# Separate row-major q operand for the relative-position matmuls, with single-buffered per-half reloads and q_sb halved per head group

A Trainium2 kernel in raw Bass, reviewed for correctness before it was run.

## The reference

~~~python
import numpy as np
import jax
import jax.numpy as jnp
def _softmax(x, axis=-1):
    return jax.nn.softmax(x, axis=axis)
def _gelu(x):
    return jax.nn.gelu(x, approximate=True)
def _silu(x):
    return jax.nn.silu(x)
def _sigmoid(x):
    return jax.nn.sigmoid(x)
def _layernorm(x, axis=-1, eps=1e-05):
    m = jnp.mean(x, axis=axis, keepdims=True)
    v = jnp.var(x, axis=axis, keepdims=True)
    return (x - m) / jnp.sqrt(v + eps)
def _scatter_add(tgt, idx, src, axis=0):
    return tgt.at[idx].add(src)
def _segment_sum(src, seg, n):
    return jax.ops.segment_sum(src, seg, n)
kernel_name = 'mk_sandwich_d1_jaxref_r8_26acef'
def setup_inputs(seed: int=0):
    np.random.seed(seed)
    _w = jnp.asarray
    def _L0_attn_setup():
        import jax, jax.numpy as jnp
        import numpy as np
        B, S, E, H, P = (2, 256, 128, 16, 256)
        HD = E // H
        key = jax.random.key(seed)
        ks = jax.random.split(key, 10)
        std = E ** (-0.5)
        x = jax.random.normal(ks[0], (B, S, E), jnp.float32)
        Wq = jax.random.normal(ks[1], (E, E), jnp.float32) * std
        Wk = jax.random.normal(ks[2], (E, E), jnp.float32) * std
        Wv = jax.random.normal(ks[3], (E, E), jnp.float32) * std
        Wo = jax.random.normal(ks[4], (E, E), jnp.float32) * std
        rel_key = jax.random.normal(ks[5], (P, HD), jnp.float32) * 0.02
        z = jnp.zeros((E,), jnp.float32)
        return {'x': x, 'Wq': Wq, 'bq': z, 'Wk': Wk, 'bk': z, 'Wv': Wv, 'bv': z, 'Wo': Wo, 'bo': z, 'rel_key': rel_key}
    _L0_attn_in = _L0_attn_setup()
    def _L0_ffn_setup():
        import jax, jax.numpy as jnp
        import numpy as np
        D_IN, D_HID = (128, 512)
        def _ternary(key, shape):
            return jax.random.randint(key, shape, -1, 2).astype(jnp.float32)
        def _tlin(x, w, s):
            return jnp.einsum('bsi,oi->bso', x, w) * s
        key = jax.random.key(seed)
        ks = jax.random.split(key, 12)
        inv = lambda fan: 1.0 / np.sqrt(fan).astype(np.float32)
        return {'x': jax.random.normal(ks[0], (4, 256, D_IN), dtype=jnp.float32), 'w1_w': _ternary(ks[1], (D_HID, D_IN)), 'w1_s': jax.random.uniform(ks[2], (D_HID,), dtype=jnp.float32) * inv(D_IN), 'w2_w': _ternary(ks[3], (D_HID, D_IN)), 'w2_s': jax.random.uniform(ks[4], (D_HID,), dtype=jnp.float32) * inv(D_IN), 'h1_w': _ternary(ks[5], (D_HID, D_HID)), 'h1_s': jax.random.uniform(ks[6], (D_HID,), dtype=jnp.float32) * inv(D_HID), 'h2_w': _ternary(ks[7], (D_HID, D_HID)), 'h2_s': jax.random.uniform(ks[8], (D_HID,), dtype=jnp.float32) * inv(D_HID), 'w3_w': _ternary(ks[9], (D_IN, D_HID)), 'w3_s': jax.random.uniform(ks[10], (D_IN,), dtype=jnp.float32) * inv(D_HID)}
    _L0_ffn_in = _L0_ffn_setup()
    _d = {'L0_attn_x': _L0_attn_in['x'], 'L0_attn_Wq': _L0_attn_in['Wq'], 'L0_attn_bq': _L0_attn_in['bq'], 'L0_attn_Wk': _L0_attn_in['Wk'], 'L0_attn_bk': _L0_attn_in['bk'], 'L0_attn_Wv': _L0_attn_in['Wv'], 'L0_attn_bv': _L0_attn_in['bv'], 'L0_attn_Wo': _L0_attn_in['Wo'], 'L0_attn_bo': _L0_attn_in['bo'], 'L0_attn_rel_key': _L0_attn_in['rel_key'], 'L0_ffn_w1_w': _L0_ffn_in['w1_w'], 'L0_ffn_w1_s': _L0_ffn_in['w1_s'], 'L0_ffn_w2_w': _L0_ffn_in['w2_w'], 'L0_ffn_w2_s': _L0_ffn_in['w2_s'], 'L0_ffn_h1_w': _L0_ffn_in['h1_w'], 'L0_ffn_h1_s': _L0_ffn_in['h1_s'], 'L0_ffn_h2_w': _L0_ffn_in['h2_w'], 'L0_ffn_h2_s': _L0_ffn_in['h2_s'], 'L0_ffn_w3_w': _L0_ffn_in['w3_w'], 'L0_ffn_w3_s': _L0_ffn_in['w3_s']}
    _x0 = _d['L0_attn_x']
    _d['L0_attn_x'] = jax.random.normal(jax.random.fold_in(jax.random.key(seed), 1), (4, 1024, 128), dtype=_x0.dtype)
    del _x0
    return _d
def reference(L0_attn_x, L0_attn_Wq, L0_attn_bq, L0_attn_Wk, L0_attn_bk, L0_attn_Wv, L0_attn_bv, L0_attn_Wo, L0_attn_bo, L0_attn_rel_key, L0_ffn_w1_w, L0_ffn_w1_s, L0_ffn_w2_w, L0_ffn_w2_s, L0_ffn_h1_w, L0_ffn_h1_s, L0_ffn_h2_w, L0_ffn_h2_s, L0_ffn_w3_w, L0_ffn_w3_s):
    def _L0_attn_ref(x, Wq, bq, Wk, bk, Wv, bv, Wo, bo, rel_key):
        import jax, jax.numpy as jnp
        import numpy as np
        B, S, E, H, P = (2, 256, 128, 16, 256)
        HD = E // H
        b, s, e = x.shape
        p, hd = rel_key.shape
        h = e // hd
        scale = hd ** (-0.5)
        def split_heads(t):
            return t.reshape(b, s, h, hd).transpose(0, 2, 1, 3)
        q = split_heads(x @ Wq + bq)
        k = split_heads(x @ Wk + bk)
        v = split_heads(x @ Wv + bv)
        scores = jnp.einsum('bhid,bhjd->bhij', q, k)
        rel = jnp.einsum('bhid,pd->bhip', q, rel_key)
        i = jnp.arange(s)[:, None]
        j = jnp.arange(s)[None, :]
        rel_idx = jnp.clip(j - i + p - 1, 0, p - 1)
        bias = jnp.take_along_axis(rel, jnp.broadcast_to(rel_idx[None, None], (b, h, s, s)), axis=3)
        causal = j <= i
        logits = jnp.where(causal[None, None], (scores + bias) * scale, -jnp.inf)
        attn = jax.nn.softmax(logits, axis=-1)
        out = jnp.einsum('bhij,bhjd->bhid', attn, v)
        out = out.transpose(0, 2, 1, 3).reshape(b, s, e)
        return out @ Wo + bo
    def _L0_ffn_ref(x, w1_w, w1_s, w2_w, w2_s, h1_w, h1_s, h2_w, h2_s, w3_w, w3_s):
        import jax, jax.numpy as jnp
        import numpy as np
        D_IN, D_HID = (128, 512)
        def _ternary(key, shape):
            return jax.random.randint(key, shape, -1, 2).astype(jnp.float32)
        def _tlin(x, w, s):
            return jnp.einsum('bsi,oi->bso', x, w) * s
        h = jax.nn.silu(_tlin(x, w1_w, w1_s)) * _tlin(x, w2_w, w2_s)
        h = jax.nn.gelu(_tlin(h, h1_w, h1_s), approximate=False)
        h = jax.nn.gelu(_tlin(h, h2_w, h2_s), approximate=False)
        return _tlin(h, w3_w, w3_s)
    x = L0_attn_x
    x = x + _layernorm(_L0_attn_ref(_layernorm(x, axis=-1), L0_attn_Wq, L0_attn_bq, L0_attn_Wk, L0_attn_bk, L0_attn_Wv, L0_attn_bv, L0_attn_Wo, L0_attn_bo, L0_attn_rel_key), axis=-1)
    x = x + _layernorm(_L0_ffn_ref(_layernorm(x, axis=-1), L0_ffn_w1_w, L0_ffn_w1_s, L0_ffn_w2_w, L0_ffn_w2_s, L0_ffn_h1_w, L0_ffn_h1_s, L0_ffn_h2_w, L0_ffn_h2_s, L0_ffn_w3_w, L0_ffn_w3_s), axis=-1)
    return x
_drawn_inputs = setup_inputs
def setup_inputs(seed=0):
    import zlib
    import numpy as np
    out = dict(_drawn_inputs(seed))
    spreads = {'L0_attn_bq': (0.0, 0.1),
     'L0_attn_bk': (0.0, 0.8),
     'L0_attn_bv': (0.0, 0.1),
     'L0_attn_bo': (0.0, 0.1)}
    factors = {'L0_attn_rel_key': 7.261}
    for name, (base, spread) in spreads.items():
        noise = np.random.default_rng([zlib.crc32(name.encode()), seed]).standard_normal(out[name].shape)
        drawn = base * np.exp(spread * noise) if base else spread * noise
        out[name] = jnp.asarray(drawn.astype(out[name].dtype))
    for name, factor in factors.items():
        out[name] = (out[name] * factor).astype(out[name].dtype)
    return out
~~~

## The kernel before

This version passed the check below.

Parts that the change does not touch are left out, as marked.

~~~python
import concourse.bass as bass
from concourse import mybir
from contextlib import ExitStack
F32 = mybir.dt.float32
F32R = mybir.dt.float32r
BF16 = mybir.dt.bfloat16
ALU = mybir.AluOpType
ACT = mybir.ActivationFunctionType
AX = mybir.AxisListType
B, S, E = 4, 1024, 128
HD, H = 8, 16
P = 256
HID = 512
TOK = B * S
BLK = 128
NB = S // BLK
HG = 4
UNITS = B * H // HG
PARTS = 3
ROWS = PARTS * PARTS * HD
KROWS = 96
EPS = 1e-5
SCALE = float(HD) ** -0.5
LIMIT = 60.0 / SCALE
GAP = 32
MASKED = -1.0e30
PIECES = [
# ... lines 28 to 37 left out
EVEN = 5
NG = len(PIECES)
FAR = [2 * i for i in range(8)]
NEAR = [2 * i + 3 for i in range(8)]
EVENW, ODDW = 16, 7
EVENB = 8 * EVENW + 2
TCOLS = 4 * BLK
SLOTS = 3
SCOLS = 2 * TCOLS
PBUFS = 4
UH = 2 * HG
NU = B * H // UH
HPS = HG // 2
STEPS = 2 * NG * HPS
ESTEPS = 2 * EVEN * HPS
SETS = 2 * NG
QB = UH * NB
RCH = SCOLS // QB
FILL = BLK // RCH
MCH = 2
MASKS = FILL // MCH
BG = H // HG
DROW = B * H * S
DVROW = B * H * 32
FC = 512
NC = S // FC
NT = FC // 128
NZ = 4
HC = HID // 128
def is_first(u):
    return isinstance(u, int) and u == 0
def ap(handle, offset, dims):
    return bass.AP(handle, offset, dims)
# ... lines 71 to 80 left out
        build(nc, ctx, x, Wq, bq, Wk, bk, Wv, bv, Wo, bo, rel, w1, s1, w2, s2, h1, sh1, h2, sh2, w3, s3, out)
def build(nc, ctx, x, Wq, bq, Wk, bk, Wv, bv, Wo, bo, rel, w1, s1, w2, s2, h1, sh1, h2, sh2, w3, s3, out):
    def sb(name, shape, dt=F32, where=ctx):
        return where.enter_context(nc.sbuf_tensor(name, shape, dt))
    def ps(name, shape, where=ctx):
        return where.enter_context(nc.psum_tensor(name, shape, F32))
    def sem(name):
        return ctx.enter_context(nc.semaphore(name))
    q_dram = nc.dram_tensor("q_dram", [PARTS, HD, B * H, S], BF16, kind="Internal")
    k_dram = nc.dram_tensor("k_dram", [HD, PARTS, B * H, S], BF16, kind="Internal")
    m_dram = nc.dram_tensor("m_dram", [PARTS, B * H, S], BF16, kind="Internal")
    v_dram = nc.dram_tensor("v_dram", [128, NB, B * H, 32], F32, kind="Internal")
    g_dram = nc.dram_tensor("g_dram", [HD, PARTS, P], BF16, kind="Internal")
    gx_dram = nc.dram_tensor("gx_dram", [HD, 3], F32, kind="Internal")
    r_dram = nc.dram_tensor("r_dram", [NB, BLK, 4 * BLK], F32, kind="Internal")
    ident = sb("ident", [128, 128])
    rel_w = sb("rel_w", [KROWS, P + BLK], BF16)
    o_all = sb("o_all", [128, UNITS * NB * 32])
    wo_sb = sb("wo_sb", [128, 128])
# ... lines 100 to 102 left out
    WEIGHTS = [("w1", w1, HC, E), ("w2", w2, HC, E), ("h1", h1, HC, HID), ("h2", h2, HC, HID), ("w3", w3, 1, HID)]
    EARLY = ()
    wnat = [sb(f"{n}_nat", [128, rows, cols]) if w in EARLY else None for w, (n, _, rows, cols) in enumerate(WEIGHTS)]
    a_small = sem("a_small")
    a_wl = [sem(f"a_wl{n}") for n in range(len(WEIGHTS))]
    def load_weight(n):
        nc.sync.dma_start(wnat[n][:, :, :], WEIGHTS[n][1].rearrange("(r p) c -> p r c", p=128)).then_inc(a_wl[n], 16)
    far_flag = sb("far_flag", [1, 1], mybir.dt.int32)
    operands = ExitStack()
    q_sb = [sb(f"q_sb{p}", [KROWS, UH * S], BF16, operands) for p in range(2)]
    k_sb = [sb(f"k_sb{p}", [KROWS, HG * S], BF16, operands) for p in range(2)]
    v_sb = [sb(f"v_sb{p}", [128, NB, HG * 32], F32, operands) for p in range(2)]
    one = ExitStack()
    wq_sb, wk_sb, wv_sb = (sb(n, [128, 128], F32, one) for n in ("wq_sb", "wk_sb", "wv_sb"))
    bq_c, bk_c, r0_c, kb_c = (sb(n, [128, 1], F32, one) for n in ("bq_c", "bk_c", "r0_c", "kb_c"))
    bv_b = sb("bv_b", [128, NB, 128], F32, one)
    rel_t = sb("rel_t", [HD, P], F32, one)
    rel_s = sb("rel_s", [HD, P], F32, one)
    rel_r = sb("rel_r", [HD, P], F32, one)
# ... lines 122 to 128 left out
    gap_one = sb("gap_one", [128, 1], F32, one)
    gap_any = sb("gap_any", [128, 1], F32, one)
    x_all = sb("x_all", [128, TOK], F32, one)
    xh = sb("xh", [128, NB, 128], F32, one)
    stats = sb("stats", [128, NB, 6], F32, one)
    mv = sb("mv", [128, NB, 2], F32, one)
    var_e, std, rstd, nmr = (sb(n, [128, NB], F32, one) for n in ("var_e", "std", "rstd", "nmr"))
    xT = sb("xT", [128, S], F32, one)
    qf, kf, q_rest, k_rest = (sb(n, [128, S], F32, one) for n in ("qf", "kf", "q_rest", "k_rest"))
    q_parts, k_parts = (sb(n, [128, PARTS, S], BF16, one) for n in ("q_parts", "k_parts"))
    q_pos = sb("q_pos", [128, S], F32, one)
    k_ext = sb("k_ext", [128, 2], F32, one)
    k_sel = sb("k_sel", [128, 2, 2 * GAP], F32, one)
    m_neg, m_rest = (sb(n, [H, S], F32, one) for n in ("m_neg", "m_rest"))
    m_parts = sb("m_parts", [H, PARTS, S], BF16, one)
    v_st = sb("v_st", [128, NB, H, 32], F32, one)
    pone = ExitStack()
    p_tr, p_q, p_k, p_v = (ps(n, [128, S], pone) for n in ("p_tr", "p_q", "p_k", "p_v"))
    s_alone = sem("s_alone")
# ... lines 148 to 158 left out
    s_xT = sem("s_xT")
    s_q, s_k, s_v = sem("s_q"), sem("s_k"), sem("s_v")
    s_qf, s_kf = sem("s_qf"), sem("s_kf")
    s_kx = sem("s_kx")
    s_sel = sem("s_sel")
    s_hi = sem("s_hi")
    s_rest = sem("s_rest")
    s_mid = sem("s_mid")
    s_low = sem("s_low")
    s_pos = sem("s_pos")
    s_u = sem("s_u")
    s_own = sem("s_own")
    s_gap = sem("s_gap")
    s_gsum = sem("s_gsum")
    s_mneg = sem("s_mneg")
    s_mhi = sem("s_mhi")
    s_mr = sem("s_mr")
    s_vst = sem("s_vst")
    s_qst, s_kst, s_mst, s_vout = sem("s_qst"), sem("s_kst"), sem("s_mst"), sem("s_vout")
    t_q = [sem(f"t_q{p}") for p in range(2)]
    t_k = [sem(f"t_k{p}") for p in range(2)]
    t_v = [sem(f"t_v{p}") for p in range(2)]
    LNS = 5
    KX = 4
    def batches(eng, body):
        body(0, True, False)
        with eng.Fori(1, B - 1) as b:
            body(b, False, False)
        body(B - 1, False, True)
    sp = nc.sync
    def load_q(u, p):
        at = u * (UH * S)
        sp.dma_start(q_sb[p][0:ROWS, :], ap(q_dram, at,
                     [[DROW, PARTS * HD], [0, PARTS], [1, UH * S]])).then_inc(t_q[p], 16)
        sp.dma_start(q_sb[p][ROWS:ROWS + PARTS, :], ap(m_dram, at,
                     [[DROW, PARTS], [1, UH * S]])).then_inc(t_q[p], 16)
    def load_k(u, hg):
        sp.dma_start(k_sb[hg][0:ROWS, :], ap(k_dram, (u * 2 + hg) * (HG * S),
                     [[0, PARTS], [DROW, PARTS * HD], [1, HG * S]])).then_inc(t_k[hg], 16)
    def load_v(u, hg):
        sp.dma_start(v_sb[hg][:, :, :], ap(v_dram, (u * 2 + hg) * (HG * 32),
                     [[NB * DVROW, 128], [DVROW, NB], [1, HG * 32]])).then_inc(t_v[hg], 16)
    with nc.Block() as block:
        @block.sync
        def _(sp):
# ... lines 204 to 221 left out
            sp.wait_ge(s_pool, 3)
            sp.dma_start(rel_w[0:ROWS, 0:P], ap(g_dram, 0, [[0, PARTS], [P, HD * PARTS], [1, P]])).then_inc(s_rw, 16)
            sp.dma_start(rel_w[0:ROWS, P:P + BLK],
                         ap(g_dram, 0, [[0, PARTS], [P, HD * PARTS], [1, BLK]])).then_inc(s_rw, 16)
            for b in range(2, B):
# ... lines 227 to 229 left out
            def shift(b):
                sp.wait_ge(s_mr, b * 2 + 2)
                sp.dma_start(ap(m_dram, b * (H * S), [[S, H], [DROW, PARTS], [1, S]]), m_parts[:, :, :]).then_inc(s_mst, 16)
            def batch(b, first, last):
                if last:
                    sp.wait_ge(s_pool, 14)
                    sp.wait_ge(s_vout, 16 * b)
                    sp.wait_ge(s_qst, 16 * PARTS * b)
                    sp.wait_ge(s_kst, 16 * PARTS * b)
                    sp.wait_ge(s_mst, 16 * (b - 1))
                    load_q(0, 0)
                    for hg in range(2):
                        load_k(0, hg)
                        load_v(0, hg)
                if not first:
                    shift(b - 1)
                for part, made in enumerate((s_hi, s_mid, s_low)):
                    sp.wait_ge(made, b * 2 + 2)
                    sp.dma_start(ap(q_dram, part * (HD * DROW) + b * (H * S), [[S, H], [DROW, HD], [1, S]]),
                                 q_parts[:, part, :]).then_inc(s_qst, 16)
                    sp.dma_start(ap(k_dram, part * DROW + b * (H * S), [[S, H], [PARTS * DROW, HD], [1, S]]),
                                 k_parts[:, part, :]).then_inc(s_kst, 16)
                    if part == 1:
                        sp.wait_ge(s_vst, b + 1)
                        sp.dma_start(ap(v_dram, b * (H * 32), [[NB * DVROW, 128], [DVROW, NB], [1, H * 32]]),
                                     v_st[:, :, :, :].rearrange("p n h d -> p n (h d)")).then_inc(s_vout, 16)
            batches(sp, batch)
            shift(B - 1)
            sp.wait_ge(s_vout, 16 * B)
            sp.wait_ge(s_qst, 16 * PARTS * B)
            sp.wait_ge(s_kst, 16 * PARTS * B)
            sp.wait_ge(s_mst, 16 * B)
        @block.gpsimd
        def _(pool):
            def step(ins, n):
                ins.then_inc(s_pool, 1)
                pool.wait_ge(s_pool, n)
            step(nc.gpsimd.memset(ident[:, :], 0.0), 1)
            step(nc.gpsimd.affine_select(out=ident[:, :], in_=ident[:, :], compare_op=ALU.not_equal, fill=1.0,
                                         base=0, pattern=[[-1, 128]], channel_multiplier=1), 2)
            step(nc.gpsimd.memset(rel_w[64:KROWS, :], 0.0), 3)
            step(nc.gpsimd.memset(hmask[:, :], 1.0), 4)
            step(nc.gpsimd.affine_select(out=hmask[:, :], in_=hmask[:, :], compare_op=ALU.is_ge, fill=0.0,
                                         base=0, pattern=[[0, 2], [-HD, GAP]], channel_multiplier=1), 5)
            step(nc.gpsimd.affine_select(out=hmask[:, :], in_=hmask[:, :], compare_op=ALU.is_ge, fill=0.0,
                                         base=HD - 1, pattern=[[0, 2], [HD, GAP]], channel_multiplier=-1), 6)
            step(nc.gpsimd.memset(v_st[:, :, :, HD:32], 0.0), 7)
            step(nc.gpsimd.memset(v_st[:, :, :, HD:HD + 1], 1.0), 8)
            step(nc.gpsimd.memset(hneg[:, :], 0.0), 9)
            step(nc.gpsimd.memset(gap_one[:, :], 0.0), 10)
            for p in range(2):
                step(nc.gpsimd.memset(q_sb[p][64:KROWS, :], 0.0), 11 + 2 * p)
                step(nc.gpsimd.memset(k_sb[p][64:KROWS, :], 1.0), 12 + 2 * p)
        @block.vector
        def _(dve):
            def layernorm(b, first, meanwhile=None):
                tile = lambda t: x_all[:, b * S + t * E:b * S + (t + 1) * E] if isinstance(b, int) \
                    else x_all[:, bass.ds(b * S + t * E, E)]
                dve.wait_ge(s_xin, b * 16 + 16)
                for t in range(NB):
                    last = nc.vector.bn_stats(stats[:, t, :], tile(t))
                last.then_inc(s_ln, 1)
                wait_alone(dve, s_ln, b * LNS + 1, s_alone)
# ... lines 293 to 321 left out
            def batch(b, first, last_batch):
                if not last_batch:
                    layernorm(b + 1, False, None if first else lambda: gap(b - 1))
                elif not first:
                    gap(b - 1)
# ... lines 327 to 342 left out
                nc.vector.scalar_tensor_tensor(out=own[:, :], in0=kf[:, :], scalar=g_ext[:, 2:3], in1=qf[:, :],
                                               op0=ALU.add, op1=ALU.mult).then_inc(s_own, 1)
                dve.wait_ge(s_hi, b * 2 + 1)
                nc.vector.tensor_tensor(q_rest[:, :], qf[:, :], q_parts[:, 0, :], ALU.subtract).then_inc(s_rest, 1)
                dve.wait_ge(s_hi, b * 2 + 2)
                nc.vector.tensor_tensor(k_rest[:, :], kf[:, :], k_parts[:, 0, :], ALU.subtract).then_inc(s_rest, 1)
                dve.wait_ge(s_v, b + 1)
# ... lines 350 to 353 left out
                if not first:
                    shift_low(b - 1)
                dve.wait_ge(s_mid, b * 2 + 1)
                nc.vector.tensor_tensor(q_parts[:, 2, :], q_rest[:, :], q_parts[:, 1, :], ALU.subtract).then_inc(s_low, 1)
                dve.wait_ge(s_mid, b * 2 + 2)
                nc.vector.tensor_tensor(k_parts[:, 2, :], k_rest[:, :], k_parts[:, 1, :], ALU.subtract).then_inc(s_low, 1)
            layernorm(0, True)
            dve.wait_ge(s_par, 8 * 16)
# ... lines 362 to 389 left out
        def _(act):
# ... lines 391 to 403 left out
            def batch(b, first, last_batch):
# ... lines 405 to 407 left out
                if not first:
                    act.wait_ge(s_rest, b * 2)
                    act.wait_ge(s_u, b * 2)
                nc.scalar.activation(qf[:, :], p_q[:, :], ACT.Identity, bias=bq_c[:, 0:1]).then_inc(s_qf, 1)
                act.wait_ge(s_k, b + 1)
                nc.scalar.activation(kf[:, :], p_k[:, :], ACT.Identity, bias=kb_c[:, 0:1]).then_inc(s_kf, 1)
                if not last_batch:
                    transposed(b + 1, False)
                if not first:
                    act.wait_ge(s_qst, b * (16 * PARTS))
                    act.wait_ge(s_kst, b * (16 * PARTS))
                act.wait_ge(s_qf, b + 1)
                nc.scalar.activation(q_parts[:, 0, :], qf[:, :], ACT.Identity).then_inc(s_hi, 1)
                act.wait_ge(s_kf, b + 1)
                nc.scalar.activation(k_parts[:, 0, :], kf[:, :], ACT.Identity).then_inc(s_hi, 1)
                nc.scalar.activation(q_pos[:, :], qf[:, :], ACT.Relu).then_inc(s_pos, 1)
                if not first:
                    shift_mid(b - 1)
                act.wait_ge(s_rest, b * 2 + 1)
                nc.scalar.activation(q_parts[:, 1, :], q_rest[:, :], ACT.Identity).then_inc(s_mid, 1)
                act.wait_ge(s_rest, b * 2 + 2)
                nc.scalar.activation(k_parts[:, 1, :], k_rest[:, :], ACT.Identity).then_inc(s_mid, 1)
                for j in range(2):
                    act.wait_ge(s_u, b * 2 + j + 1)
# ... lines 432 to 444 left out
        def _(pe):
            pe.wait_ge(s_pool, 2)
            def transposes(b, first):
                pe.wait_ge(s_xh, b + 1)
                if isinstance(b, int) and b == 1:
                    pe.wait_ge(s_xT, 2)
                elif not first:
# ... lines 452 to 525 left out
    ODD_AT = {0: 0, 2: 1, 4: 2, 7: 3, 9: 4, 12: 5, 14: 6, 16: 7}
    EVEN_AT = {20: 0, 21: 1, 23: 2, 24: 3, 26: 4, 27: 5, 29: 6, 30: 7}
    ACT_ODD = {1, 3, 5, 7}
    ACT_EVEN = {1, 4, 6}
    PV_AT = [6, 7, 8, 10, 12, 15, 16, 18, 20, 22, 25, 26, 28, 30, 34, 35, 36, 38]
    KEEP_AT = {13: 0, 23: 1}
    SUM_AT = {31: 0, STEPS + 3: 1}
    TURN_AT = {32: 0, STEPS + 4: 1}
    NORM_AT = {33: 0, STEPS + 5: 1}
    LATEST = STEPS + 5
    def step(k):
        odd, k = (0, k) if k < ESTEPS else (1, k - ESTEPS)
        per = (NG - EVEN if odd else EVEN) * HPS
        hg, k = divmod(k, per)
        return odd * EVEN + k // HPS, hg, k % HPS
    def set_of(m):
        g, hg, _ = step(m * HPS)
        return g, hg
    def entries(u):
        got = []
        for k in range(STEPS):
            got.append(("scores", u * STEPS + k))
            if k in ODD_AT:
                got.append(("odd", u * FILL + ODD_AT[k]))
            if k in EVEN_AT and u < NU - 1:
                got.append(("even", (u + 1) * FILL + EVEN_AT[k]))
        return got
    SLOT_OF, BEFORE = {}, {}
    order = [("even", c) for c in range(FILL)] + [e for u in range(NU) for e in entries(u)]
    for at, entry in enumerate(order):
        SLOT_OF[entry] = at % SLOTS
        BEFORE[entry] = order[at - SLOTS] if at >= SLOTS else None
    def by_act(kind, c):
        return c % FILL in (ACT_ODD if kind == "odd" else ACT_EVEN)
    fills = [e for e in order if e[0] != "scores"]
    CD, CA = {}, {}
    for at, (kind, c) in enumerate(fills):
        CA[kind, c] = sum(by_act(*e) for e in fills[:at + 1])
        CD[kind, c] = at + 1 - CA[kind, c]
    REL = {e: at + 1 for at, e in enumerate(fills)}
    def freed(eng, entry):
# ... lines 567 to 572 left out
        elif by_act(kind, c):
            eng.wait_ge(t_ca, CA[before])
        else:
            eng.wait_ge(t_cd, CD[before])
    def filled(eng, entry):
        eng.wait_ge(t_cd, CD[entry])
        eng.wait_ge(t_ca, CA[entry])
    def fill_views(kind, c, slot):
        r = (c % FILL) * RCH
        got = p_s[slot][:, :].rearrange("p (r h i) -> p h i r", h=UH, i=NB)
        if kind == "odd":
            to = odd_b[:, :].rearrange("p (h i r) -> p h i r", h=UH, i=ODDW)
            return to[:, :, :, r:r + RCH], got[:, :, 1:, :]
        got = p_s[slot][:, :].rearrange("p (r q) -> p q r", q=QB)
        return ap(even_b, NEAR[0] * BLK + r, [[EVENB * BLK, 128], [2 * BLK, QB], [1, RCH]]), got
    with nc.Block() as block:
        @block.sync
        def _(sp):
            load_q(1, 1)
            for w in EARLY:
                load_weight(w)
            for dst, src in [(wo_sb[:, :], Wo), (bo_b[:, :], ap(bo.tensor, 0, [[0, 128], [1, 128]])),
                             (s3_c[:, :], s3.rearrange("(p a) -> p a", a=1))] + \
                    [(d[:, :], ap(v.tensor, 0, [[1, 128], [128, HC]]))
                     for d, v in ((s1_c, s1), (s2_c, s2), (sh1_c, sh1), (sh2_c, sh2))]:
                sp.dma_start(dst, src).then_inc(a_small, 16)
            for u in range(1, NU):
                sp.wait_ge(t_s, u * STEPS - (NG - EVEN) * HPS)
                load_k(u, 0)
                sp.wait_ge(t_pv, u * SETS - (NG - EVEN))
                load_v(u, 0)
                sp.wait_ge(t_s, u * STEPS)
                load_k(u, 1)
                if u + 1 < NU:
                    load_q(u + 1, (u + 1) % 2)
                sp.wait_ge(t_pv, u * SETS)
                load_v(u, 1)
        @block.gpsimd
        def _(pool):
            def masks(u, m):
                r = m * MCH * RCH
                filled(pool, ("even", u * FILL + (m + 1) * MCH - 1))
                blocks = [[EVENB * BLK, 128], [2 * BLK, QB], [1, MCH * RCH]]
                far, near = (ap(even_b, kind[0] * BLK + r, blocks) for kind in (FAR, NEAR))
                nc.gpsimd.affine_select(out=far, in_=near, compare_op=ALU.is_ge, fill=0.0, base=-1 - r,
                                        pattern=[[0, QB], [-1, MCH * RCH]],
                                        channel_multiplier=1).then_inc(t_far, 1)
                wait_alone(pool, t_far, u * MASKS + m + 1, t_alone)
                nc.gpsimd.affine_select(out=near, in_=near, compare_op=ALU.is_ge, fill=MASKED, base=r,
                                        pattern=[[0, QB], [1, MCH * RCH]],
                                        channel_multiplier=-1).then_inc(t_near, 1)
            for u in range(NU):
                for m in range(MASKS):
                    masks(u, m)
        @block.tensor
        def _(pe):
            def scores(u, k):
                g, hg, hp = step(k)
                entry = ("scores", u * STEPS + k)
                if k in (0, EVEN * HPS):
                    pe.wait_ge(t_k[hg], (u + 1) * 16)
                freed(pe, entry)
                slot = p_s[SLOT_OF[entry]]
                for x in range(2):
                    h = hp * 2 + x
                    for j, i, n, col in PIECES[g]:
                        c = x * TCOLS + col * BLK
                        at = (hg * HG + h) * S + i * BLK
                        last = nc.tensor.matmul(slot[:, c:c + n * BLK],
                                                k_sb[hg][:, h * S + j * BLK:h * S + (j + 1) * BLK],
                                                ap(q_sb[u % 2], at, [[UH * S, KROWS], [2 * BLK, n], [1, BLK]]),
                                                start=True, stop=True)
                last.then_inc(t_s, 1)
            def relative(kind, c):
                entry = (kind, c)
                u = c // FILL
                if kind == "even" and c % FILL == 0:
                    pe.wait_ge(t_q[u % 2], (u // 2 + 1) * 32)
                freed(pe, entry)
                slot = p_s[SLOT_OF[entry]]
                q = q_sb[u % 2][:, :].rearrange("k (q r) -> k r q", r=BLK)
                for x in range(RCH):
                    r = (c % FILL) * RCH + x
                    w0 = BLK - 1 - r if kind == "odd" else P - 1 - r
                    last = nc.tensor.matmul(slot[:, x * QB:(x + 1) * QB], rel_w[:, w0:w0 + BLK], q[:, r, :],
                                            start=True, stop=True)
                last.then_inc(t_rel, 1)
            def values(u, m):
                g, hg = set_of(m)
                n = u * SETS + m
                pe.wait_ge(t_exp, (n + 1) * HPS)
                if g == 0:
                    pe.wait_ge(t_v[hg], (u + 1) * 16)
                if g == 0 and n > 0:
                    if hg:
                        pe.wait_ge(t_ev, u * 2 + hg)
                    else:
                        pe.wait_ge(t_o, u * 2)
                if g == EVEN:
                    if hg:
                        pe.wait_ge(t_o, u * 2 + 1)
                    else:
                        pe.wait_ge(t_ev, u * 2 + 2)
                for j, i, blocks, col in PIECES[g]:
                    at = (i % 2) * TCOLS + (i // 2) * BLK
                    for h in range(HG):
                        last = nc.tensor.matmul(p_o[32 * h:32 * h + 32, at:at + blocks * BLK],
                                                v_sb[hg][:, j, h * 32:(h + 1) * 32],
                                                probs[n % PBUFS][:, h, col * BLK:(col + blocks) * BLK],
                                                start=(g in (0, 1, EVEN) or (g == EVEN + 1 and j == 1)),
                                                stop=(g in (EVEN - 1, NG - 1)))
                last.then_inc(t_pv, 1)
            def outputs(u, hg):
                pe.wait_ge(t_acc, u * 2 + hg + 1)
                for n in range(NB):
                    at = (n % 2) * TCOLS + (n // 2) * BLK
                    last = nc.tensor.transpose(p_o[:, n * BLK:(n + 1) * BLK], o_acc[:, hg, at:at + BLK], ident[:, :])
                last.then_inc(t_otr, 1)
            def late(u, k):
                if k in PV_AT:
                    values(u, PV_AT.index(k))
                if k in TURN_AT:
                    outputs(u, TURN_AT[k])
            for c in range(FILL):
                relative("even", c)
            for u in range(NU):
                for k in range(STEPS):
                    scores(u, k)
                    if k in ODD_AT:
                        relative("odd", u * FILL + ODD_AT[k])
                    if k in EVEN_AT and u < NU - 1:
                        relative("even", (u + 1) * FILL + EVEN_AT[k])
                    if u > 0:
                        late(u - 1, k + STEPS)
                    late(u, k)
            for k in range(STEPS, LATEST + 1):
                late(NU - 1, k)
        @block.vector
        def _(dve):
            def even_term(h, pos, dims):
                return ap(even_b, (h * EVENW + pos) * BLK, [[EVENB * BLK, 128], [EVENW * BLK, 2]] + dims)
            def odd_term(h, pos, dims):
                return ap(odd_b, (h * ODDW + pos) * BLK, [[UH * ODDW * BLK, 128], [ODDW * BLK, 2]] + dims)
            def columns(slot, col, dims):
                return ap(p_s[slot], col * BLK, [[SCOLS, 128], [TCOLS, 2]] + dims)
            def add(u, k):
# ... lines 719 to 724 left out
                if k == ESTEPS:
                    filled(dve, ("odd", u * FILL + FILL - 1))
                dve.wait_ge(t_s, n + 1)
                if g < EVEN:
                    run = [[1, (4 if g == 4 else 2) * BLK]]
# ... lines 730 to 744 left out
            def copy_fill(kind, c):
# ... lines 746 to 749 left out
                if u > 0:
                    dve.wait_ge(t_add, u * STEPS if kind == "odd" else (u - 1) * STEPS + ESTEPS)
                dve.wait_ge(t_rel, REL[entry])
                to, got = fill_views(kind, c, SLOT_OF[entry])
                nc.vector.tensor_copy(to, got).then_inc(t_cd, 1)
            def sum_up(u, hg):
                dve.wait_ge(t_pv, u * SETS + (2 * EVEN + (hg + 1) * (NG - EVEN)))
                nc.vector.tensor_tensor(o_acc[:, hg, BLK:S], o_acc[:, hg, BLK:S], p_o[:, BLK:S],
                                        ALU.add).then_inc(t_acc, 1)
# ... lines 759 to 788 left out
        def _(act):
            def exps(u, k):
                n = u * STEPS + k
                m, hp = divmod(n, HPS)
                if hp == 0 and m >= PBUFS:
                    act.wait_ge(t_pv, m - PBUFS + 1)
                act.wait_ge(t_add, n + 1)
                nc.scalar.activation(probs[m % PBUFS][:, hp * 2:hp * 2 + 2, :].rearrange("p h c -> p (h c)"),
                                     p_s[SLOT_OF["scores", n]][:, :], ACT.Exp, scale=SCALE).then_inc(t_exp, 1)
            def copy_fill(kind, c):
# ... lines 799 to 802 left out
                if u > 0:
                    act.wait_ge(t_add, u * STEPS if kind == "odd" else (u - 1) * STEPS + ESTEPS)
                act.wait_ge(t_rel, REL[entry])
                to, got = fill_views(kind, c, SLOT_OF[entry])
                nc.scalar.activation(to, got, ACT.Copy).then_inc(t_ca, 1)
            def keep(u, hg):
                act.wait_ge(t_pv, u * SETS + (hg + 1) * EVEN)
                if u > 0:
                    act.wait_ge(t_otr, (u - 1) * 2 + hg + 1)
# ... lines 812 to 814 left out
            for u in range(NU):
                for k in range(STEPS):
# ... lines 817 to 821 left out
                    if k in EVEN_AT and u < NU - 1:
                        copy_fill("even", (u + 1) * FILL + EVEN_AT[k])
    ptwo.close()
    two.close()
    operands.close()
    stage3(nc, sb, ps, sem, ident, o_all, x, out, WEIGHTS, EARLY, wnat, load_weight, a_wl, a_small, wo_sb, bo_b,
           s1_c, s2_c, sh1_c, sh2_c, s3_c)
def largest_scores(nc, sem, ident, rel_w, far_flag, q_sb, q_dram, k_dram, m_dram, r_dram):
    W = 4 * BLK
    got = ExitStack()
    q_h = got.enter_context(nc.sbuf_tensor("q_h", [ROWS, S], BF16))
    k_h = got.enter_context(nc.sbuf_tensor("k_h", [ROWS, S], BF16))
    terms = got.enter_context(nc.sbuf_tensor("terms", [BLK, NB, W], F32))
    skewed = got.enter_context(nc.sbuf_tensor("skewed", [BLK, NB, 3 * BLK], F32))
    neg_max = got.enter_context(nc.sbuf_tensor("neg_max", [BLK, NB], F32))
    rest = [got.enter_context(nc.sbuf_tensor(f"rest{i}", [NB, BLK], F32)) for i in range(PARTS - 1)]
    parts = got.enter_context(nc.sbuf_tensor("parts", [NB, PARTS, BLK], BF16))
    p_w = [got.enter_context(nc.psum_tensor(f"p_w{i}", [BLK, 2, W], F32)) for i in range(4)]
# ... lines 840 to 850 left out
    e_out = sem("e_out")
    e_back = sem("e_back")
    HEADS = B * H
    def taken(eng):
        return eng.value_load(far_flag[0:1, 0:1], min_val=0, max_val=1) > 0
    with nc.Block() as block:
        @block.sync
        def _(sp):
            def head(g, first):
                if not first:
                    sp.wait_ge(e_part, g * 5)
                sp.dma_start(q_h[:, :], ap(q_dram, g * S, [[DROW, PARTS * HD], [0, PARTS], [1, S]])).then_inc(e_load, 16)
                sp.dma_start(k_h[:, :], ap(k_dram, g * S, [[0, PARTS], [DROW, PARTS * HD], [1, S]])).then_inc(e_load, 16)
                sp.wait_ge(e_copy, g + 1)
                sp.dma_start(ap(r_dram, 0, [[W, BLK], [BLK * W, NB], [1, W]]), terms[:, :, :]).then_inc(e_skew, 16)
                sp.wait_ge(e_skew, g * 32 + 16)
                sp.dma_start(skewed[:, :, :], ap(r_dram, BLK - 1, [[W - 1, BLK], [BLK * W, NB], [1, 3 * BLK]])).then_inc(e_skew, 16)
                sp.wait_ge(e_part, g * 5 + 5)
                sp.dma_start(ap(m_dram, g * S, [[BLK, NB], [DROW, PARTS], [1, BLK]]), parts[:, :, :]).then_inc(e_out, 16)
            with sp.If(taken(sp)):
                sp.wait_ge(e_zero, 1)
                turns(sp, HEADS, head)
                sp.wait_ge(e_out, 16 * HEADS)
                sp.dma_start(q_sb[0][ROWS:ROWS + PARTS, :], ap(m_dram, 0, [[DROW, PARTS], [1, UH * S]])).then_inc(e_back, 16)
                sp.wait_ge(e_back, 16)
        @block.gpsimd
        def _(pool):
            def head(g, first):
                wait_alone(pool, e_skew, g * 32 + 32, e_alone)
                nc.gpsimd.affine_select(out=skewed[:, :, :], in_=skewed[:, :, :], compare_op=ALU.is_ge, fill=MASKED,
                                        base=2 * BLK, pattern=[[0, NB], [-1, 3 * BLK]], channel_multiplier=1).then_inc(e_mask, 1)
            with pool.If(taken(pool)):
                turns(pool, HEADS, head)
        @block.tensor
        def _(pe):
            def head(g, first):
# ... lines 887 to 889 left out
                for i in range(NB):
                    last = nc.tensor.matmul(p_w[i // 2][:, i % 2, 0:P + BLK], q_h[:, i * BLK:(i + 1) * BLK],
                                            rel_w[0:ROWS, :], start=True, stop=True)
                last.then_inc(e_rel, 1)
                pe.wait_ge(e_copy, g + 1)
# ... lines 895 to 907 left out
        def _(dve):
            def head(g, first):
# ... lines 910 to 931 left out
                for part in range(PARTS):
                    nc.vector.tensor_copy(parts[:, part, :], source).then_inc(e_part, 1)
                    if part < PARTS - 1:
                        dve.wait_ge(e_part, g * 5 + 2 * part + 1)
                        nc.vector.tensor_tensor(rest[part][:, :], source, parts[:, part, :], ALU.subtract).then_inc(e_part, 1)
                        dve.wait_ge(e_part, g * 5 + 2 * part + 2)
                        source = rest[part][:, :]
            with dve.If(taken(dve)):
# ... lines 940 to 942 left out
def stage3(nc, sb, ps, sem, ident, o_all, x, out, WEIGHTS, EARLY, wnat, load_weight, a_wl, a_small, wo_sb, bo_b,
# ... lines 944 to 992 left out
    PRE, POST = 15, 6
    ACTS = 3 * HC * NC
    GHI = 2 * HC * NC
    ZT = NC * (2 * HC + 2 * HC + 1)
    TILES = [(0, k, w, o) for k in range(NC) for o in range(HC) for w in range(2)]
# ... lines 998 to 1014 left out
    with nc.Block() as block:
# ... lines 1016 to 1038 left out
        @block.gpsimd
        def _(pool):
            def gather(n):
                pool.wait_ge(r_otr, n * NC)
                src = heads_of(n)
                nc.gpsimd.tensor_copy(o_cur[:, :, :].rearrange("p n (g d) -> p n g d", g=BG), src).then_inc(r_oc, 1)
            gather(1)
            with pool.Fori(2, B) as n:
# ... lines 1047 to 1159 left out
        def _(act):
# ... lines 1161 to 1166 left out
            def low_sum(w):
                act.wait_ge(a_wlo, max(i for i, (k, _, _) in enumerate(wbanks) if k == w) + 1)
                nc.scalar.activation(act_f[w - 2][:, :, :], wlo[w][:, :, :].bitcast(F32), ACT.Abs,
                                     accum_out=low_max[:, w:w + 1]).then_inc(a_lowa, 1)
# ... lines 1171 to 1245 left out
        def _(dve):
# ... lines 1247 to 1343 left out
            def low_parts(w):
                dve.wait_ge(a_wlo, max(i for i, (k, _, _) in enumerate(wbanks) if k == w) + 1)
                nc.vector.tensor_reduce(out=low_max[:, w:w + 1], in_=wlo[w][:, :, :].bitcast(F32), op=ALU.max,
                                        axis=AX.XY, apply_absolute_value=True).then_inc(a_low, 1)
# ... lines 1348 to 1393 left out
_INS = ['L0_attn_x', 'L0_attn_Wq', 'L0_attn_bq', 'L0_attn_Wk', 'L0_attn_bk', 'L0_attn_Wv', 'L0_attn_bv', 'L0_attn_Wo',
        'L0_attn_bo', 'L0_attn_rel_key', 'L0_ffn_w1_w', 'L0_ffn_w1_s', 'L0_ffn_w2_w', 'L0_ffn_w2_s', 'L0_ffn_h1_w',
        'L0_ffn_h1_s', 'L0_ffn_h2_w', 'L0_ffn_h2_s', 'L0_ffn_w3_w', 'L0_ffn_w3_s']
def kernel(**inputs):
# ... lines 1398 to 1403 left out
    for name in _INS:
        a = _np.ascontiguousarray(inputs[name])
        arrays[f"in_{name}_dram"] = a
        args.append(nc.dram_tensor(f"in_{name}_dram", a.shape, _mybir.dt.from_np(a.dtype), kind="ExternalInput").ap())
    args.append(nc.dram_tensor("out_dram", (B, S, E), _mybir.dt.float32, kind="ExternalOutput").ap())
# ... lines 1409 to 1412 left out
~~~

## The change

The relative-position matmuls read q with a stride of 128 elements. The change has GpSimd write a turned copy of each q part, so that the eight block entries of one row lie together, and stores it in `qr_dram`. The matmuls then read it from a new 72-row buffer, `q_rows`. `q_rows` is refilled in two halves as the odd fills of the previous unit finish with each half. `q_sb` now serves only the scores and is held per head group like `k_sb`, so the operand space stays the same.

~~~diff
--- before.py
+++ after.py
@@ -86,8 +86,9 @@
         return where.enter_context(nc.psum_tensor(name, shape, F32))
     def sem(name):
         return ctx.enter_context(nc.semaphore(name))
     q_dram = nc.dram_tensor("q_dram", [PARTS, HD, B * H, S], BF16, kind="Internal")
+    qr_dram = nc.dram_tensor("qr_dram", [PARTS, HD, B * H, S], BF16, kind="Internal")
     k_dram = nc.dram_tensor("k_dram", [HD, PARTS, B * H, S], BF16, kind="Internal")
     m_dram = nc.dram_tensor("m_dram", [PARTS, B * H, S], BF16, kind="Internal")
     v_dram = nc.dram_tensor("v_dram", [128, NB, B * H, 32], F32, kind="Internal")
     g_dram = nc.dram_tensor("g_dram", [HD, PARTS, P], BF16, kind="Internal")
@@ -108,9 +109,10 @@
     def load_weight(n):
         nc.sync.dma_start(wnat[n][:, :, :], WEIGHTS[n][1].rearrange("(r p) c -> p r c", p=128)).then_inc(a_wl[n], 16)
     far_flag = sb("far_flag", [1, 1], mybir.dt.int32)
     operands = ExitStack()
-    q_sb = [sb(f"q_sb{p}", [KROWS, UH * S], BF16, operands) for p in range(2)]
+    q_sb = [sb(f"q_sb{p}", [KROWS, HG * S], BF16, operands) for p in range(2)]
+    q_rows = sb("q_rows", [ROWS, UH * S], BF16, operands)
     k_sb = [sb(f"k_sb{p}", [KROWS, HG * S], BF16, operands) for p in range(2)]
     v_sb = [sb(f"v_sb{p}", [128, NB, HG * 32], F32, operands) for p in range(2)]
     one = ExitStack()
     wq_sb, wk_sb, wv_sb = (sb(n, [128, 128], F32, one) for n in ("wq_sb", "wk_sb", "wv_sb"))
@@ -134,8 +136,9 @@
     mv = sb("mv", [128, NB, 2], F32, one)
     var_e, std, rstd, nmr = (sb(n, [128, NB], F32, one) for n in ("var_e", "std", "rstd", "nmr"))
     xT = sb("xT", [128, S], F32, one)
     qf, kf, q_rest, k_rest = (sb(n, [128, S], F32, one) for n in ("qf", "kf", "q_rest", "k_rest"))
+    q_turned = sb("q_turned", [128, PARTS, S], BF16, one)
     q_parts, k_parts = (sb(n, [128, PARTS, S], BF16, one) for n in ("q_parts", "k_parts"))
     q_pos = sb("q_pos", [128, S], F32, one)
     k_ext = sb("k_ext", [128, 2], F32, one)
     k_sel = sb("k_sel", [128, 2, 2 * GAP], F32, one)
@@ -164,8 +167,10 @@
     s_hi = sem("s_hi")
     s_rest = sem("s_rest")
     s_mid = sem("s_mid")
     s_low = sem("s_low")
+    s_turned = sem("s_turned")
+    s_rst = sem("s_rst")
     s_pos = sem("s_pos")
     s_u = sem("s_u")
     s_own = sem("s_own")
     s_gap = sem("s_gap")
@@ -177,22 +182,29 @@
     s_qst, s_kst, s_mst, s_vout = sem("s_qst"), sem("s_kst"), sem("s_mst"), sem("s_vout")
     t_q = [sem(f"t_q{p}") for p in range(2)]
     t_k = [sem(f"t_k{p}") for p in range(2)]
     t_v = [sem(f"t_v{p}") for p in range(2)]
+    t_qr = sem("t_qr")
     LNS = 5
     KX = 4
     def batches(eng, body):
         body(0, True, False)
         with eng.Fori(1, B - 1) as b:
             body(b, False, False)
         body(B - 1, False, True)
     sp = nc.sync
-    def load_q(u, p):
-        at = u * (UH * S)
-        sp.dma_start(q_sb[p][0:ROWS, :], ap(q_dram, at,
-                     [[DROW, PARTS * HD], [0, PARTS], [1, UH * S]])).then_inc(t_q[p], 16)
-        sp.dma_start(q_sb[p][ROWS:ROWS + PARTS, :], ap(m_dram, at,
-                     [[DROW, PARTS], [1, UH * S]])).then_inc(t_q[p], 16)
+    def load_rows(u, half):
+        width = S // 2
+        for copy in range(PARTS):
+            to = ap(q_rows, copy * (UH * S) + half * width, [[PARTS * UH * S, PARTS * HD], [S, UH], [1, width]])
+            sp.dma_start(to, ap(qr_dram, u * (UH * S) + half * width,
+                                [[DROW, PARTS * HD], [S, UH], [1, width]])).then_inc(t_qr, 16)
+    def load_q(u, hg):
+        at = (u * 2 + hg) * (HG * S)
+        sp.dma_start(q_sb[hg][0:ROWS, :], ap(q_dram, at,
+                     [[DROW, PARTS * HD], [0, PARTS], [1, HG * S]])).then_inc(t_q[hg], 16)
+        sp.dma_start(q_sb[hg][ROWS:ROWS + PARTS, :], ap(m_dram, at,
+                     [[DROW, PARTS], [1, HG * S]])).then_inc(t_q[hg], 16)
     def load_k(u, hg):
         sp.dma_start(k_sb[hg][0:ROWS, :], ap(k_dram, (u * 2 + hg) * (HG * S),
                      [[0, PARTS], [DROW, PARTS * HD], [1, HG * S]])).then_inc(t_k[hg], 16)
     def load_v(u, hg):
@@ -236,11 +248,13 @@
                     sp.wait_ge(s_vout, 16 * b)
                     sp.wait_ge(s_qst, 16 * PARTS * b)
                     sp.wait_ge(s_kst, 16 * PARTS * b)
                     sp.wait_ge(s_mst, 16 * (b - 1))
-                    load_q(0, 0)
+                    sp.wait_ge(s_rst, 16 * PARTS * b)
+                    sp.dma_start(q_rows[:, :], ap(qr_dram, 0, [[DROW, PARTS * HD], [0, PARTS], [1, UH * S]])).then_inc(t_qr, 16)
                     for hg in range(2):
                         load_k(0, hg)
+                        load_q(0, hg)
                         load_v(0, hg)
                 if not first:
                     shift(b - 1)
                 for part, made in enumerate((s_hi, s_mid, s_low)):
@@ -248,16 +262,20 @@
                     sp.dma_start(ap(q_dram, part * (HD * DROW) + b * (H * S), [[S, H], [DROW, HD], [1, S]]),
                                  q_parts[:, part, :]).then_inc(s_qst, 16)
                     sp.dma_start(ap(k_dram, part * DROW + b * (H * S), [[S, H], [PARTS * DROW, HD], [1, S]]),
                                  k_parts[:, part, :]).then_inc(s_kst, 16)
+                    sp.wait_ge(s_turned, b * PARTS + part + 1)
+                    sp.dma_start(ap(qr_dram, part * (HD * DROW) + b * (H * S), [[S, H], [DROW, HD], [1, S]]),
+                                 q_turned[:, part, :]).then_inc(s_rst, 16)
                     if part == 1:
                         sp.wait_ge(s_vst, b + 1)
                         sp.dma_start(ap(v_dram, b * (H * 32), [[NB * DVROW, 128], [DVROW, NB], [1, H * 32]]),
                                      v_st[:, :, :, :].rearrange("p n h d -> p n (h d)")).then_inc(s_vout, 16)
             batches(sp, batch)
             shift(B - 1)
             sp.wait_ge(s_vout, 16 * B)
             sp.wait_ge(s_qst, 16 * PARTS * B)
+            sp.wait_ge(s_rst, 16 * PARTS * B)
             sp.wait_ge(s_kst, 16 * PARTS * B)
             sp.wait_ge(s_mst, 16 * B)
         @block.gpsimd
         def _(pool):
@@ -279,8 +297,15 @@
             step(nc.gpsimd.memset(gap_one[:, :], 0.0), 10)
             for p in range(2):
                 step(nc.gpsimd.memset(q_sb[p][64:KROWS, :], 0.0), 11 + 2 * p)
                 step(nc.gpsimd.memset(k_sb[p][64:KROWS, :], 1.0), 12 + 2 * p)
+            for b in range(B):
+                for part, (made, n) in enumerate(((s_hi, b * 2 + 1), (s_mid, b * 2 + 1), (s_low, b * 2 + 1))):
+                    pool.wait_ge(made, n)
+                    if b > 0 and part == 0:
+                        pool.wait_ge(s_rst, 16 * PARTS * b)
+                    nc.gpsimd.tensor_copy(q_turned[:, part, :].rearrange("p (r i) -> p r i", i=NB),
+                                          q_parts[:, part, :].rearrange("p (i r) -> p r i", i=NB)).then_inc(s_turned, 1)
         @block.vector
         def _(dve):
             def layernorm(b, first, meanwhile=None):
                 tile = lambda t: x_all[:, b * S + t * E:b * S + (t + 1) * E] if isinstance(b, int) \
@@ -413,8 +438,9 @@
                 nc.scalar.activation(kf[:, :], p_k[:, :], ACT.Identity, bias=kb_c[:, 0:1]).then_inc(s_kf, 1)
                 if not last_batch:
                     transposed(b + 1, False)
                 if not first:
+                    act.wait_ge(s_turned, b * PARTS)
                     act.wait_ge(s_qst, b * (16 * PARTS))
                     act.wait_ge(s_kst, b * (16 * PARTS))
                 act.wait_ge(s_qf, b + 1)
                 nc.scalar.activation(q_parts[:, 0, :], qf[:, :], ACT.Identity).then_inc(s_hi, 1)
@@ -587,27 +613,25 @@
         return ap(even_b, NEAR[0] * BLK + r, [[EVENB * BLK, 128], [2 * BLK, QB], [1, RCH]]), got
     with nc.Block() as block:
         @block.sync
         def _(sp):
-            load_q(1, 1)
             for w in EARLY:
                 load_weight(w)
             for dst, src in [(wo_sb[:, :], Wo), (bo_b[:, :], ap(bo.tensor, 0, [[0, 128], [1, 128]])),
                              (s3_c[:, :], s3.rearrange("(p a) -> p a", a=1))] + \
                     [(d[:, :], ap(v.tensor, 0, [[1, 128], [128, HC]]))
                      for d, v in ((s1_c, s1), (s2_c, s2), (sh1_c, sh1), (sh2_c, sh2))]:
                 sp.dma_start(dst, src).then_inc(a_small, 16)
             for u in range(1, NU):
-                sp.wait_ge(t_s, u * STEPS - (NG - EVEN) * HPS)
-                load_k(u, 0)
-                sp.wait_ge(t_pv, u * SETS - (NG - EVEN))
-                load_v(u, 0)
-                sp.wait_ge(t_s, u * STEPS)
-                load_k(u, 1)
-                if u + 1 < NU:
-                    load_q(u + 1, (u + 1) % 2)
-                sp.wait_ge(t_pv, u * SETS)
-                load_v(u, 1)
+                for half in range(2):
+                    sp.wait_ge(t_rel, REL["odd", (u - 1) * FILL + (half + 1) * (FILL // 2) - 1])
+                    load_rows(u, half)
+                for hg in range(2):
+                    sp.wait_ge(t_s, u * STEPS - (1 - hg) * (NG - EVEN) * HPS)
+                    load_k(u, hg)
+                    load_q(u, hg)
+                    sp.wait_ge(t_pv, u * SETS - (1 - hg) * (NG - EVEN))
+                    load_v(u, hg)
         @block.gpsimd
         def _(pool):
             def masks(u, m):
                 r = m * MCH * RCH
@@ -630,32 +654,34 @@
                 g, hg, hp = step(k)
                 entry = ("scores", u * STEPS + k)
                 if k in (0, EVEN * HPS):
                     pe.wait_ge(t_k[hg], (u + 1) * 16)
+                    pe.wait_ge(t_q[hg], (u + 1) * 32)
                 freed(pe, entry)
                 slot = p_s[SLOT_OF[entry]]
                 for x in range(2):
                     h = hp * 2 + x
                     for j, i, n, col in PIECES[g]:
                         c = x * TCOLS + col * BLK
-                        at = (hg * HG + h) * S + i * BLK
+                        at = h * S + i * BLK
                         last = nc.tensor.matmul(slot[:, c:c + n * BLK],
                                                 k_sb[hg][:, h * S + j * BLK:h * S + (j + 1) * BLK],
-                                                ap(q_sb[u % 2], at, [[UH * S, KROWS], [2 * BLK, n], [1, BLK]]),
+                                                ap(q_sb[hg], at, [[HG * S, KROWS], [2 * BLK, n], [1, BLK]]),
                                                 start=True, stop=True)
                 last.then_inc(t_s, 1)
             def relative(kind, c):
                 entry = (kind, c)
                 u = c // FILL
-                if kind == "even" and c % FILL == 0:
-                    pe.wait_ge(t_q[u % 2], (u // 2 + 1) * 32)
+                if kind == "even" and c % (FILL // 2) == 0:
+                    half = (c % FILL) // (FILL // 2)
+                    pe.wait_ge(t_qr, 16 if u == 0 else 16 + (u - 1) * (2 * PARTS * 16) + (half + 1) * (PARTS * 16))
                 freed(pe, entry)
                 slot = p_s[SLOT_OF[entry]]
-                q = q_sb[u % 2][:, :].rearrange("k (q r) -> k r q", r=BLK)
+                q = q_rows[:, :].rearrange("k (h r i) -> k r h i", h=UH, i=NB)
                 for x in range(RCH):
                     r = (c % FILL) * RCH + x
                     w0 = BLK - 1 - r if kind == "odd" else P - 1 - r
-                    last = nc.tensor.matmul(slot[:, x * QB:(x + 1) * QB], rel_w[:, w0:w0 + BLK], q[:, r, :],
+                    last = nc.tensor.matmul(slot[:, x * QB:(x + 1) * QB], rel_w[0:ROWS, w0:w0 + BLK], q[:, r, :, :],
                                             start=True, stop=True)
                 last.then_inc(t_rel, 1)
             def values(u, m):
                 g, hg = set_of(m)
@@ -870,10 +896,12 @@
             with sp.If(taken(sp)):
                 sp.wait_ge(e_zero, 1)
                 turns(sp, HEADS, head)
                 sp.wait_ge(e_out, 16 * HEADS)
-                sp.dma_start(q_sb[0][ROWS:ROWS + PARTS, :], ap(m_dram, 0, [[DROW, PARTS], [1, UH * S]])).then_inc(e_back, 16)
-                sp.wait_ge(e_back, 16)
+                for hg in range(2):
+                    sp.dma_start(q_sb[hg][ROWS:ROWS + PARTS, :],
+                                 ap(m_dram, hg * (HG * S), [[DROW, PARTS], [1, HG * S]])).then_inc(e_back, 16)
+                sp.wait_ge(e_back, 32)
         @block.gpsimd
         def _(pool):
             def head(g, first):
                 wait_alone(pool, e_skew, g * 32 + 32, e_alone)
~~~

## The check

The check is the build for the chip, then a run in the instruction-level simulator with its race detector on. The run must end, and the outputs must be finite and agree with the reference within bounds. The ways it can end:

A. it passes
B. a data race: two accesses to the same memory (SBUF, PSUM or DRAM) that nothing orders, a PSUM bank conflict among them
C. a semaphore race: a wait that different increments can meet, or an increment or clear that is not ordered with a wait and can change what the wait sees
D. deadlock or hang: instructions wait on each other for ever, whether the build finds the cycle, the simulator stops, or the run times out
E. NaN or inf turns up in an output or on the way
F. wrong values: finite, but they differ from the reference by more than the check allows
G. a read of memory that was never written or still holds another tile's data, or an access out of bounds
H. the build refuses the kernel: no space, an operand or instruction that the hardware rules do not allow, or a check of the builder such as low-precision accumulation
I. the chip stops the program with an error

## The review, before the run

**Layout.** `q_turned` puts `q[i*128+r]` at `r*8+i`. `q_rows` viewed as `"k (h r i) -> k r h i"` therefore yields 64 columns in (h, i) order, the order the old `(q r)` view gave. Chunk c covers r from 16c to 16c+15, so chunks 0–3 read columns 0–511 of each head and chunks 4–7 read 512–1023. This matches `half * width`. Row (part, d, copy) is `3*(part*8+d)+copy`, which the three strided loads reproduce; the last row is 71. Dropping rows 72–95 is harmless, since `rel_w` was zero there.

**Space.** Before, `q_sb` took 2 × 16 KiB. Now it takes 2 × 8 KiB plus 16 KiB for `q_rows`, so stage two is unchanged. Stage one gains 6 KiB for `q_turned`. The visible buffers leave room, but some allocations are not shown. Three semaphores are added.

**Stage one.**
- `q_parts` reuse: ACT waits `s_turned >= b*PARTS` before overwriting part 0. Its part 1 follows in program order, and DVE's part 2 follows through `s_mid`. Safe.
- `q_turned` reuse: GpSimd waits `s_rst >= 48*b`, and SP cannot issue batch b's stores before `s_turned`. No later increment can fill that count. Safe.
- The copies wait `s_hi`, `s_mid` and `s_low` at `b*2+1`, the q increment of each pair. Safe.
- `qr_dram` reads for unit 0 follow `s_rst >= 144`; later units follow 192. Safe.
- No cycle appears among SP, GpSimd, ACT and DVE.

**`q_sb` in stage two.** With NG = 9 and STEPS = 36, the last hg 0 scores are at step 27. The wait `u*36 - 8` frees that half, and `u*36` frees hg 1. Each load adds 32 to `t_q[hg]`, and PE waits `(u+1)*32` at steps 0 and 10. The next load is issued only after PE has passed that wait. Safe. The far branch reloads both halves and waits 32.

**`q_rows` reuse.** `load_rows(u, half)` waits `t_rel` for the last odd chunk of that half in unit u-1. The even chunks of u-1 are earlier still. PE may still read half 1 while half 0 is rewritten, but the columns are disjoint. The write-after-read side is safe.

**`t_qr`, the place that deserves the least trust.** One semaphore counts the initial load and both halves of every unit. Take u = 1. The initial load leaves 16. Half 0 issues three DMAs after odd chunk 3 (step 7), worth 48. Half 1 issues three more after odd chunk 7 (step 16), also worth 48.

PE reaches even chunk 0 of unit 1 at step 20 and waits `16 + 0 + 48 = 64`. SP never waits for half 0 to land before issuing half 1. Half 1 depends only on a `t_rel` increment that PE made before this wait, so all six DMAs can be in flight.

The value 64 can then be met by any mix of their increments, for example two half 0 loads plus one half 1 load. PE would read a partition copy of half 0 that has not landed. The Trainium skill's DMA page gives this rule: DMAs in flight that share a semaphore make an intermediate count say nothing about which data has landed, and issue order on one queue does not fix completion order.

The half 1 wait (112 for u = 1) is a full count and is sound, as is the initial 16. The half 0 wait recurs for u = 1..7. The code shown elsewhere avoids such partial counts, with `t_k[hg]`, `t_v[hg]`, `t_q[hg]` and `a_wl[n]` each separate. Half 0 has about nine steps' head start, so the simulated values would probably be right. A detector that checks ordering should still object to the wait. A semaphore per half would close it.

**Other doubts.** The DMA destination steps three partitions in its leading dimension. The one-row rule on the skill's SBUF page is for compute operands, so this looks legal. Numerics are unchanged, because the bf16 copy is exact.

Chances: A 0.17, B 0.07, C 0.67, D 0.01, E 0.01, F 0.02, G 0.01, H 0.04, I 0.00.

Forecast: C

## The result

The version failed with a semaphore race.

~~~text
SemaphoreRace: PE (I-2088) waits for semaphore $151 t_qr >= 64, which can be met by SP (I-1267) (incremented it to 32), SP (I-1268) (incremented it to 48), SP (I-1269) (incremented it to 64) and also by SP (I-1271) (incremented it to 80), SP (I-1272) (incremented it to 96), SP (I-1273) (incremented it to 112): on hardware the wait may pass after either.
~~~

## The repair

A later version passed the same check. Against the failing version:

~~~diff
--- before.py
+++ after.py
@@ -177,33 +177,33 @@
     s_gsum = sem("s_gsum")
     s_mneg = sem("s_mneg")
     s_mhi = sem("s_mhi")
     s_mr = sem("s_mr")
     s_vst = sem("s_vst")
     s_qst, s_kst, s_mst, s_vout = sem("s_qst"), sem("s_kst"), sem("s_mst"), sem("s_vout")
     t_q = [sem(f"t_q{p}") for p in range(2)]
     t_k = [sem(f"t_k{p}") for p in range(2)]
     t_v = [sem(f"t_v{p}") for p in range(2)]
-    t_qr = sem("t_qr")
+    t_qr = [sem(f"t_qr{half}") for half in range(2)]
     LNS = 5
     KX = 4
     def batches(eng, body):
         body(0, True, False)
         with eng.Fori(1, B - 1) as b:
             body(b, False, False)
         body(B - 1, False, True)
     sp = nc.sync
     def load_rows(u, half):
         width = S // 2
         for copy in range(PARTS):
             to = ap(q_rows, copy * (UH * S) + half * width, [[PARTS * UH * S, PARTS * HD], [S, UH], [1, width]])
             sp.dma_start(to, ap(qr_dram, u * (UH * S) + half * width,
-                                [[DROW, PARTS * HD], [S, UH], [1, width]])).then_inc(t_qr, 16)
+                                [[DROW, PARTS * HD], [S, UH], [1, width]])).then_inc(t_qr[half], 16)
     def load_q(u, hg):
         at = (u * 2 + hg) * (HG * S)
         sp.dma_start(q_sb[hg][0:ROWS, :], ap(q_dram, at,
                      [[DROW, PARTS * HD], [0, PARTS], [1, HG * S]])).then_inc(t_q[hg], 16)
         sp.dma_start(q_sb[hg][ROWS:ROWS + PARTS, :], ap(m_dram, at,
                      [[DROW, PARTS], [1, HG * S]])).then_inc(t_q[hg], 16)
     def load_k(u, hg):
         sp.dma_start(k_sb[hg][0:ROWS, :], ap(k_dram, (u * 2 + hg) * (HG * S),
                      [[0, PARTS], [DROW, PARTS * HD], [1, HG * S]])).then_inc(t_k[hg], 16)
@@ -244,19 +244,19 @@
                 sp.dma_start(ap(m_dram, b * (H * S), [[S, H], [DROW, PARTS], [1, S]]), m_parts[:, :, :]).then_inc(s_mst, 16)
             def batch(b, first, last):
                 if last:
                     sp.wait_ge(s_pool, 14)
                     sp.wait_ge(s_vout, 16 * b)
                     sp.wait_ge(s_qst, 16 * PARTS * b)
                     sp.wait_ge(s_kst, 16 * PARTS * b)
                     sp.wait_ge(s_mst, 16 * (b - 1))
                     sp.wait_ge(s_rst, 16 * PARTS * b)
-                    sp.dma_start(q_rows[:, :], ap(qr_dram, 0, [[DROW, PARTS * HD], [0, PARTS], [1, UH * S]])).then_inc(t_qr, 16)
+                    sp.dma_start(q_rows[:, :], ap(qr_dram, 0, [[DROW, PARTS * HD], [0, PARTS], [1, UH * S]])).then_inc(t_qr[0], 16)
                     for hg in range(2):
                         load_k(0, hg)
                         load_q(0, hg)
                         load_v(0, hg)
                 if not first:
                     shift(b - 1)
                 for part, made in enumerate((s_hi, s_mid, s_low)):
                     sp.wait_ge(made, b * 2 + 2)
                     sp.dma_start(ap(q_dram, part * (HD * DROW) + b * (H * S), [[S, H], [DROW, HD], [1, S]]),
@@ -667,19 +667,22 @@
                                                 k_sb[hg][:, h * S + j * BLK:h * S + (j + 1) * BLK],
                                                 ap(q_sb[hg], at, [[HG * S, KROWS], [2 * BLK, n], [1, BLK]]),
                                                 start=True, stop=True)
                 last.then_inc(t_s, 1)
             def relative(kind, c):
                 entry = (kind, c)
                 u = c // FILL
                 if kind == "even" and c % (FILL // 2) == 0:
                     half = (c % FILL) // (FILL // 2)
-                    pe.wait_ge(t_qr, 16 if u == 0 else 16 + (u - 1) * (2 * PARTS * 16) + (half + 1) * (PARTS * 16))
+                    if u == 0 or half == 0:
+                        pe.wait_ge(t_qr[0], 16 + u * (PARTS * 16))
+                    else:
+                        pe.wait_ge(t_qr[1], u * (PARTS * 16))
                 freed(pe, entry)
                 slot = p_s[SLOT_OF[entry]]
                 q = q_rows[:, :].rearrange("k (h r i) -> k r h i", h=UH, i=NB)
                 for x in range(RCH):
                     r = (c % FILL) * RCH + x
                     w0 = BLK - 1 - r if kind == "odd" else P - 1 - r
                     last = nc.tensor.matmul(slot[:, x * QB:(x + 1) * QB], rel_w[0:ROWS, w0:w0 + BLK], q[:, r, :, :],
                                             start=True, stop=True)
                 last.then_inc(t_rel, 1)
~~~

## Why

The fault is one counter shared by two independent refills. `load_rows` ends every DMA with `.then_inc(t_qr, 16)` whichever half it fills, and `relative` waits for an intermediate value of that counter.

The numbers for unit 1 match the message:

- The initial load of `q_rows` adds 16.
- `load_rows(1, 0)` issues PARTS = 3 DMAs, which count to 32, 48 and 64. These fit I-1267, I-1268 and I-1269.
- `load_rows(1, 1)` issues three more, to 80, 96 and 112. These fit I-1271, I-1272 and I-1273.
- PE's wait before even chunk 0 of unit 1 is `16 + (u - 1) * (2 * PARTS * 16) + (half + 1) * (PARTS * 16)` = 16 + 0 + 48 = 64. No other unit or half gives 64.

Next, whether anything keeps the second group away from that wait. In PE's program order, odd chunk 3 of unit 0 is at step 7, odd chunk 7 at step 16, and even chunk 0 of unit 1 at step 20. SP issues half 0 once `t_rel` shows odd chunk 3, and half 1 once it shows odd chunk 7.

Both releases come before PE's wait, and SP does not wait for half 0 to land before it issues half 1. All six DMAs may be in flight when PE tests for 64. Increments from half 1 can then stand in for missing ones from half 0, which is what "can be met by ... and also by" reports. That SP issues the groups in order does not help, because completion order is not issue order.

The `t_qr` waits of u = 0 and of half 1 do not have this defect. For u = 0 the value 16 is the only increment that can exist. The half 1 wait (112 at u = 1) is everything issued so far. The next `load_rows` needs odd chunk 3 of the following unit's steps, which PE reaches after that wait.

The half 0 wait has the same form for u = 1 to 7. The message names only the first, so the printed result does not show the later ones.

The repair makes `t_qr` a list of two and lets `load_rows` increment `t_qr[half]`. The initial load goes to `t_qr[0]`. PE now waits `t_qr[0]` for `16 + u * (PARTS * 16)`, still 64 at u = 1, but now only the initial load and the three half 0 DMAs can supply it. The half 1 wait is `u * (PARTS * 16)` on `t_qr[1]`.

Each is the full total on its own semaphore. The next load of the same half waits for odd chunks that PE runs after passing this wait, so no later increment can fill in. For u = 0, both waits ask `t_qr[0]` for 16, because the initial load fills both halves at once.

This cures the fault: passing the wait now means that the awaited half has landed. All changed lines of the repair belong to this one change; the turned layout, `q_sb` per head group, the `t_rel` gates and the buffer sizes stay as they were. Since the later version passed, none of those needed a change for this check.

The evidence does not settle whether the failing version computed right values. Only the race message is shown.

## On a chip

Yes, it could do harm: PE could pass the wait and multiply with rows of half 0 that still hold the previous unit's q, so that the relative terms, and with them the scores, come out wrong. By the Trainium skill's DMA page, two in-flight DMAs sharing a semaphore can do this, and a DMA from SP on k < 16 engines has 16 − k added at once. If the 24-row patterns here go out as written, k is 12, so issuing half 1 adds 12 before any of its data lands; how often half 0 would still be late was not run.

## The review in hindsight

The review was right in letter and cause. The deciding step was "SP never waits for half 0 to land before issuing half 1. Half 1 depends only on a `t_rel` increment that PE made before this wait, so all six DMAs can be in flight." It worked the wait out to 64 for u = 1, the value in the message. It also found the half 1 wait and the initial 16 sound, which the count under Why bears out; the repair moves the half 1 wait to its own semaphore, so it does not test that one. The proposed cure, "A semaphore per half would close it", is the one that was made.

One point was left out. The remark on the nine-step head start concerns simulated values, which no run shown tests. For the chip, the review did not note that the engine count from a 24-row pattern, if it goes out as written, lets half 1 add to the counter at issue, without waiting for any data. This does not affect the forecast.

## What to carry to other kernels

When a buffer is split into parts that are refilled separately, count the increments per part. For a wait on a shared DMA semaphore, check that its value is the total of everything that can have been issued by then; below that total, increments of other DMAs can stand in for missing ones, unless the issuer waits for the counted DMAs to land before it issues those others. For each wait, find the next DMA on the same semaphore and ask what stops it from being issued before the waiter has passed; a gate that the waiter itself opened earlier does not. Give each in-flight part its own semaphore, since issue order on one queue does not fix completion order.
